# A change to a kernel

A Trainium2 kernel in raw Bass. Each change is traced through the code before it is run; then its result is given, and at the end why.

## The inputs

From the reference program:

~~~python
kernel_name = 'mk_prb_d1_jaxref_r8_938b06'
~~~

The reference program's inputs, by name, type and shape:

~~~text
L0_attn_x: float32 [16, 256, 128]
L0_attn_ln1_w: float32 [128]
L0_attn_ln1_b: float32 [128]
L0_attn_Wqk: float32 [32, 128]
L0_attn_bqk: float32 [32]
L0_attn_Wv: float32 [256, 128]
L0_attn_bv: float32 [256]
L0_attn_Wg: float32 [256, 128]
L0_attn_bg: float32 [256]
L0_attn_Wo: float32 [128, 256]
L0_attn_bo: float32 [128]
L0_attn_ln2_w: float32 [128]
L0_attn_ln2_b: float32 [128]
L0_attn_gamma: float32 [4, 32]
L0_attn_beta: float32 [4, 32]
L0_attn_pos_emb: float32 [65]
L0_ffn_W_r: float32 [128, 128]
L0_ffn_W_k: float32 [128, 128]
L0_ffn_W_v: float32 [128, 128]
L0_ffn_mu_r: float32 [128]
L0_ffn_mu_k: float32 [128]
~~~

## The kernel

This version passes the check below. Parts that the changes do not touch are left out, as marked.

~~~python
from contextlib import ExitStack
import concourse.bass as bass
from concourse import mybir
# ... lines 4 to 9 stand in the diff
D = 128
QK = 32
E = 256
EC = E // P
GROUP = 64
UNIT = 512
NB = UNIT // SEQ
NT = UNIT // P
MAX_REL = 32
EPS = 1e-5
W_QK, W_V, W_G, W_O, W_R, W_K, W_F = 0, 64, 320, 576, 832, 960, 1088
W_ALL = 1216
V_LN1W, V_LN1B, V_MUR, V_MUK, V_BG, V_BQK, V_HEADS = 0, 1, 2, 3, 4, 6, 7
V_ALL = 11
C_ID, C_ROPE, C_HEADEYE, C_MASK, C_SEL, C_SPLIT = 0, 128, 384, 416, 544, 672
C_ALL = 675
def block_kernel(nc, x, weights, vectors, bv, bo, ln2_w, ln2_b, pos_emb, consts, out):
    tokens = x.shape[0] * x.shape[1]
    units = tokens // UNIT
    assert x.shape[1] == SEQ and tokens % UNIT == 0 and units % 2 == 0 and units >= 4
    x_units = x.rearrange("(u b) (t p) d -> u p (b t) d", b=NB, p=P)
    out_units = out.rearrange("(u b) (t p) d -> u p (b t) d", b=NB, p=P)
    scratch = nc.dram_tensor("bias_rows", (GROUP, P), F32, kind="Internal").ap()
    with ExitStack() as ctx:
        def sb(name, shape, dt=F32):
            return ctx.enter_context(nc.sbuf_tensor(name, shape, dt))
        def sem(name):
            return ctx.enter_context(nc.semaphore(name))
        w = sb("w", [P, W_ALL])
        vec = sb("vec", [P, V_ALL])
        cst = sb("cst", [P, C_ALL])
        brow = sb("brow", [P, E + D])
        bhi = sb("bhi", [P, E + D], BF16)
        bmid = sb("bmid", [P, E + D], BF16)
        brest = sb("brest", [P, E + D])
        brest2 = sb("brest2", [P, E + D])
        bsum = sb("bsum", [P, E + D])
        bsum2 = sb("bsum2", [P, E + D])
        bv3 = sb("bv3", [P, 2, E], BF16)
        bo3 = sb("bo3", [P, NT, D], BF16)
        ones = sb("ones", [P, P], BF16)
        ln2w = sb("ln2w", [P, D])
        ln2b = sb("ln2b", [P, D])
        pos = sb("pos", [2 * MAX_REL + 1, 1])
        posb = sb("posb", [2 * MAX_REL + 1, GROUP])
# ... lines 55 to 77 stand in the diff
        kr = sb("kr", [P, UNIT])
        kact = sb("kact", [P, UNIT])
        rt = sb("rt", [P, UNIT])
        ffn = sb("ffn", [P, UNIT])
        xb = sb("xb", [P, NT, D])
# ... lines 83 to 96 stand in the diff
        mv2 = sb("mv2", [P, NT, 2])
        var3 = sb("var3", [P, NT])
        rstd3 = sb("rstd3", [P, NT])
        o1 = sb("o1", [P, NT, D])
        Y = sb("Y", [P, NT, D])
# ... lines 102 to 113 stand in the diff
        biasrow_stored, bias_loaded = sem("biasrow_stored"), sem("bias_loaded")
        x_loaded = [sem(f"x_loaded{p}") for p in range(2)]
# ... lines 116 to 151 stand in the diff
        def _(sp):
# ... lines 153 to 169 stand in the diff
                sp.dma_start(out_units[u], Y[:]).then_inc(y_stored, 16)
            slot(0, 0, True)
            with sp.Fori(0, units // 2 - 2) as j:
                slot(j, 1, True)
                slot(j + 1, 0, True)
            slot(units // 2 - 2, 1, True)
            slot(units // 2 - 1, 0, False)
            slot(units // 2 - 1, 1, False)
            sp.wait_ge(y_stored, 16 * units)
# ... lines 179 to 402 stand in the diff
            act.dma_start(vec[:], vectors).then_inc(vec_loaded, 16)
            act.dma_start(pos[:], pos_emb.unsqueeze(1)).then_inc(pos_loaded, 16)
            act.dma_start(brow[:, 0:E], bv.unsqueeze(0).to_broadcast([P, E])).then_inc(brow_loaded, 16)
            act.dma_start(brow[:, E:E + D], bo.unsqueeze(0).to_broadcast([P, D])).then_inc(brow_loaded, 16)
            act.dma_start(ln2w[:], ln2_w.unsqueeze(0).to_broadcast([P, D])).then_inc(ln2_loaded, 16)
# ... lines 408 to 419 stand in the diff
                               ACT.Identity).then_inc(xnT_ready, 1)
            def silu_qk(n):
# ... lines 422 to 458 stand in the diff
                act.activation(kr[:], p_k, ACT.Relu).then_inc(kr_ready, 1)
                act.wait_ge(r_done, u + 1)
# ... lines 461 to 546 stand in the diff
                if later(u):
                    pe.wait_ge(o1_ready, NT * u)
                for t in range(NT):
                    last = pe.matmul(p_r[:, tile(t)], xr[:].rearrange("p b n -> p (b n)")[:, tile(t)],
                                     w[:, W_R:W_R + D], start=True, stop=True)
# ... lines 552 to 564 stand in the diff
                        pe.matmul(p_att[:, c, tile(t)], v[:, t, c * P:(c + 1) * P], a2[:, t, :],
                                  start=(t == 0), stop=False, skip_group_check=True)
                pe.wait_ge(kact_ready, u + 1)
                for t in range(NT):
                    last = pe.matmul(p_ffn[:, tile(t)], kact[:, tile(t)], wf[:],
                                     start=True, stop=True)
# ... lines 571 to 594 stand in the diff
                          start=True, stop=False, skip_group_check=True)
                pe.wait_ge(gated_ready, EC * (u + 1))
                for t in range(NT):
                    for c in range(EC):
                        last = pe.matmul(p_o[:, tile(t)], gated[:, c, tile(t)],
                                         w[:, W_O + c * D:W_O + (c + 1) * D], start=False,
                                         stop=(c == EC - 1), skip_group_check=True)
                last.then_inc(o_done, 1)
                if more:
                    rotary_heads(u + 1)
                    project_values(u + 1)
            pipeline(pe, first, slot)
def constants():
    import numpy as np
    half = QK // 2
    c = np.zeros((P, C_ALL), np.float32)
    c[:, C_ID:C_ID + P] = np.eye(P)
    inv = np.float32(10000.0) ** (-np.arange(half, dtype=np.float32) / np.float32(half))
    angle = np.arange(SEQ, dtype=np.float32)[None, :] * inv.astype(np.float32)[:, None]
    cos, sin = np.cos(angle.astype(np.float64)), np.sin(angle.astype(np.float64))
    table = np.concatenate([cos, cos, -sin, sin])
    c[:, C_ROPE:C_ROPE + SEQ] = np.concatenate([table, table])
    c[:, C_HEADEYE:C_HEADEYE + QK] = np.tile(np.eye(QK), (4, 1))
    block = np.arange(P) // GROUP
    c[:, C_MASK:C_MASK + P] = np.where(block[:, None] == block[None, :], 0.0, -3e38)
    away = np.minimum(np.abs(np.arange(P) - (GROUP - 1)), MAX_REL)
    c[:, C_SEL:C_SEL + P] = np.arange(P)[:, None] == away[None, :]
    c[0:3, C_SPLIT:C_SPLIT + 3] = np.eye(3)
    return c
def kernel(L0_attn_x, L0_attn_ln1_w, L0_attn_ln1_b, L0_attn_Wqk, L0_attn_bqk, L0_attn_Wv, L0_attn_bv,
           L0_attn_Wg, L0_attn_bg, L0_attn_Wo, L0_attn_bo, L0_attn_ln2_w, L0_attn_ln2_b, L0_attn_gamma,
           L0_attn_beta, L0_attn_pos_emb, L0_ffn_W_r, L0_ffn_W_k, L0_ffn_W_v, L0_ffn_mu_r, L0_ffn_mu_k):
    import numpy as np
    import concourse.bacc as bacc
    from concourse.bass_utils import run_bass_kernel_spmd
    x = np.ascontiguousarray(L0_attn_x)
    half = QK // 2
    swap = np.r_[half:QK, 0:half]
    wo = np.asarray(L0_attn_Wo).T
# ... lines 634 to 637 left out
    vectors[:, V_LN1W] = L0_attn_ln1_w
    vectors[:, V_LN1B] = L0_attn_ln1_b
    vectors[:, V_MUR] = L0_ffn_mu_r
    vectors[:, V_MUK] = L0_ffn_mu_k
    vectors[:, V_BG:V_BG + EC] = np.asarray(L0_attn_bg).reshape(EC, P).T
    bqk, gamma, beta = np.asarray(L0_attn_bqk), np.asarray(L0_attn_gamma), np.asarray(L0_attn_beta)
    vectors[0:2 * QK, V_BQK] = np.concatenate([bqk, bqk[swap]])
# ... lines 645 to 658 left out
~~~

## The check

Each version is built for the chip and then run in the instruction-level simulator with its race detector on. The run must end, and the outputs must be finite and agree with the reference within bounds. A version can fail by a data race, a semaphore race, a deadlock, NaN or inf, wrong values, a read of memory that it has not written, or a refusal by the build. The simulator fills memory that was never written with NaN and refuses most reads of bytes that still belong to an earlier tile.

## Change 1, to the kernel above

~~~diff
--- before.py
+++ after.py
@@ -4,6 +4,7 @@
 ALU = mybir.AluOpType
 ACT = mybir.ActivationFunctionType
 F32 = mybir.dt.float32
+F32R = mybir.dt.float32r
 BF16 = mybir.dt.bfloat16
 P = 128
 SEQ = 256
@@ -55,23 +56,24 @@
         biasrow = sb("biasrow", [GROUP, P])
         bias = sb("bias", [P, P])
         heads = sb("heads", [P, 4 * QK])
-        mhalf = sb("mhalf", [P, NT])
-        eps = sb("eps", [P, NT])
+        mhalf = sb("mhalf", [P, 2, NT])
         wf = sb("wf", [P, D])
+        wn = sb("wn", [P, W_O])
+        whi = sb("whi", [P, W_O], F32R)
+        wlo = sb("wlo", [P, W_O], F32R)
+        ln1b_wide = sb("ln1b_wide", [P, P])
+        pbias = sb("pbias", [P, EC + 1])
         X = [sb(f"X{p}", [P, NT, D]) for p in range(2)]
         st = sb("st", [P, NT, 6])
         mv = sb("mv", [P, NT, 2])
-        var1 = sb("var1", [P, NT])
-        rstd1 = sb("rstd1", [P, NT])
-        var2a = sb("var2a", [P, NT])
-        var2b = sb("var2b", [P, NT])
-        var2 = sb("var2", [P, NT])
-        rstd12a = sb("rstd12a", [P, NT])
-        rstd12 = sb("rstd12", [P, NT])
+        var = sb("var", [P, 2, NT])
+        rstd = sb("rstd", [P, 2, NT])
+        shift1 = sb("shift1", [P, NT])
         xn = sb("xn", [P, NT, D])
         xa = sb("xa", [P, NT, D])
         xnT = sb("xnT", [P, NB, SEQ + 1])
-        xaT = sb("xaT", [P, UNIT])
+        xhi = sb("xhi", [P, UNIT], F32R)
+        xlo = sb("xlo", [P, UNIT], F32R)
         step = sb("step", [P, NB, SEQ])
         xr = sb("xr", [P, NB, SEQ])
         xk = sb("xk", [P, NB, SEQ])
@@ -83,14 +85,13 @@
         rest = sb("rest", [P, UNIT])
         s = sb("s", [2 * QK, UNIT])
         Z = sb("Z", [P, NB, SEQ])
-        q = sb("q", [2 * QK, UNIT])
+        hd = sb("hd", [P, UNIT])
         k = sb("k", [QK, UNIT])
         lk = sb("lk", [P, NT, QK])
         v = sb("v", [P, NT, E])
         g = [sb(f"g{p}", [P, EC, UNIT]) for p in range(2)]
         a1 = sb("a1", [P, NT, P])
         a2 = sb("a2", [P, NT, P])
-        kvT = sb("kvT", [P, NB * EC, QK])
         kv = sb("kv", [2 * QK, NB, E])
         gated = sb("gated", [P, EC, UNIT])
         st2 = sb("st2", [P, NT, 6])
@@ -102,12 +103,13 @@
         ps = ctx.enter_context(nc.psum_tensor("ps", [P, 8, 512], F32))
         ident = cst[:, C_ID:C_ID + P]
         rope = cst[:, C_ROPE:C_ROPE + SEQ]
-        p_lk = p_kvT = p_qk = ps[:, 0, :]
-        p_heads = p_k = p_kv = ps[:, 1, :]
+        p_lk = p_kv = p_qk = ps[:, 0, :]
+        p_heads = p_k = ps[:, 1, :]
         p_r = p_o = ps[:, 2, :]
         p_att = p_v = ps[:, 3:5, :]
         p_scores = p_ffn = ps[:, 5, :]
         p_xn, p_xa = ps[:, 6, :], ps[:, 7, :]
+        p_posrow = ps[0:GROUP, 3, 0:P]
         p_g = ps[:, 6:8, :]
         w_loaded, vec_loaded, cst_loaded = sem("w_loaded"), sem("vec_loaded"), sem("cst_loaded")
         brow_loaded, ln2_loaded, pos_loaded = sem("brow_loaded"), sem("ln2_loaded"), sem("pos_loaded")
@@ -116,36 +118,38 @@
         y_stored = sem("y_stored")
         setup_dve, setup_pe, setup_pool = sem("setup_dve"), sem("setup_pe"), sem("setup_pool")
         split_step = sem("split_step")
-        stats_ready, aggr_ready = sem("stats_ready"), sem("aggr_ready")
-        pool_small = sem("pool_small")
-        rstd1_ready, rstd3_ready = sem("rstd1_ready"), sem("rstd3_ready")
-        xn_ready, xT_done = sem("xn_ready"), sem("xT_done")
-        xaT_ready, xnT_ready = sem("xaT_ready"), sem("xnT_ready")
+        w_split, pbias_done, pbias_ready = sem("w_split"), sem("pbias_done"), sem("pbias_ready")
+        stats_ready, aggr_ready, var_ready = sem("stats_ready"), sem("aggr_ready"), sem("var_ready")
+        rstd_ready, shift1_ready = sem("rstd_ready"), sem("shift1_ready")
+        xa_ready, xn_ready, xT_done = sem("xa_ready"), sem("xn_ready"), sem("xT_done")
+        xhi_ready, xlo_ready, xnT_ready = sem("xhi_ready"), sem("xlo_ready"), sem("xnT_ready")
         step_ready, mix_ready = sem("step_ready"), sem("mix_ready")
         qk_done, s_ready, Z_ready = sem("qk_done"), sem("s_ready"), sem("Z_ready")
         heads_done, lk_done = sem("heads_done"), sem("lk_done")
-        q_ready, lk_ready = sem("q_ready"), sem("lk_ready")
+        heads_ready, lk_ready = sem("heads_ready"), sem("lk_ready")
         g_done, g_ready, v_done, v_ready = sem("g_done"), sem("g_ready"), sem("v_done"), sem("v_ready")
         scores_done, a1_ready, a2_ready = sem("scores_done"), sem("a1_ready"), sem("a2_ready")
         k_done, kr_ready, kact_ready = sem("k_done"), sem("kr_ready"), sem("kact_ready")
         r_done, rt_ready = sem("r_done"), sem("rt_ready")
         ffnv_done, ffn_ready, xb_ready, rest_ready = (
             sem("ffnv_done"), sem("ffn_ready"), sem("xb_ready"), sem("rest_ready"))
-        kvT_done, kvT_ready, kv_done, kv_ready = (
-            sem("kvT_done"), sem("kvT_ready"), sem("kv_done"), sem("kv_ready"))
+        kv_done, kv_ready = sem("kv_done"), sem("kv_ready")
         att_done, gated_ready, o_done = sem("att_done"), sem("gated_ready"), sem("o_done")
-        stats3_ready, aggr3_ready, o1_ready, y_ready = (
-            sem("stats3_ready"), sem("aggr3_ready"), sem("o1_ready"), sem("y_ready"))
+        stats3_ready, aggr3_ready, var3_ready, rstd3_ready, o1_ready, y_ready = (
+            sem("stats3_ready"), sem("aggr3_ready"), sem("var3_ready"), sem("rstd3_ready"),
+            sem("o1_ready"), sem("y_ready"))
         block = ctx.enter_context(nc.Block())
         def later(u):
             return not isinstance(u, int) or u > 0
-        def pipeline(eng, first, slot):
+        def pipeline(eng, first, slot, last=None):
             first()
             slot(0, 0, True)
             with eng.Fori(0, units // 2 - 1) as j:
                 slot(j, 1, True)
                 slot(j + 1, 0, True)
             slot(units // 2 - 1, 1, False)
+            if last:
+                last()
         def following(i, p):
             return (i, 1) if p == 0 else (i + 1, 0)
         @block.sync
@@ -153,17 +157,19 @@
             sp.dma_start(X[0][:], x_units[0]).then_inc(x_loaded[0], 16)
             sp.dma_start(w[:], weights).then_inc(w_loaded, 16)
             sp.dma_start(X[1][:], x_units[1]).then_inc(x_loaded[1], 16)
-            sp.wait_ge(setup_dve, 2)
+            sp.wait_ge(setup_dve, 3)
             sp.dma_start(scratch, biasrow[:]).then_inc(biasrow_stored, 16)
             sp.wait_ge(biasrow_stored, 16)
             skewed = bass.AP(scratch.tensor, GROUP - 1, [[P - 1, GROUP], [1, GROUP]])
-            sp.wait_ge(setup_dve, 3)
+            sp.wait_ge(setup_dve, 4)
             for h in range(P // GROUP):
                 at = slice(h * GROUP, (h + 1) * GROUP)
                 sp.dma_start(bias[at, at], skewed).then_inc(bias_loaded, 16)
             def slot(i, p, load):
                 u = i * 2 + p
                 if load:
+                    sp.wait_ge(xa_ready, u + 1)
+                    sp.wait_ge(xn_ready, u + 1)
                     sp.wait_ge(xb_ready, u + 1)
                     sp.dma_start(X[p][:], x_units[u + 2]).then_inc(x_loaded[p], 16)
                 sp.wait_ge(y_ready, NT * (u + 1))
@@ -179,224 +185,258 @@
         @block.gpsimd
         def _(pool):
             pool.memset(mhalf[:], -0.5).then_inc(setup_pool, 1)
-            pool.memset(eps[:], EPS).then_inc(setup_pool, 1)
             pool.memset(ones[:], 1.0).then_inc(setup_pool, 1)
             for b in range(NB):
                 pool.memset(xnT[:, b, 0:1], 0.0).then_inc(setup_pool, 1)
-            pool.wait_ge(setup_pool, 3 + NB)
+            pool.wait_ge(setup_pool, 2 + NB)
             pool.wait_ge(cst_loaded, 16)
-            def rstds(i, p, n):
-                base = n * 5
-                pool.wait_ge(aggr_ready, NT * (n + 1))
-                pool.tensor_tensor(var1[:], mv[:, :, 1], eps[:], ALU.add).then_inc(pool_small, 1)
-                pool.wait_ge(pool_small, base + 1)
-                if later(n):
+            def rstds(n):
+                pool.wait_ge(var_ready, 2 * (n + 1))
+                if later(n):
+                    pool.wait_ge(xa_ready, n)
                     pool.wait_ge(xn_ready, n)
-                pool.tensor_tensor(rstd1[:], var1[:], mhalf[:], ALU.pow).then_inc(pool_small, 1)
-                pool.wait_ge(pool_small, base + 2)
-                pool.tensor_tensor(var2a[:], rstd1[:], rstd1[:], ALU.mult).then_inc(pool_small, 1)
-                pool.wait_ge(pool_small, base + 3)
-                pool.tensor_tensor(var2b[:], var2a[:], mv[:, :, 1], ALU.mult).then_inc(pool_small, 1)
-                pool.wait_ge(pool_small, base + 4)
-                pool.tensor_tensor(var2[:], var2b[:], eps[:], ALU.add).then_inc(pool_small, 1)
-                pool.wait_ge(pool_small, base + 5)
-                pool.tensor_tensor(rstd12a[:], var2[:], mhalf[:], ALU.pow).then_inc(rstd1_ready, 1)
-                pool.wait_ge(rstd1_ready, 2 * n + 1)
-                pool.tensor_tensor(rstd12[:], rstd12a[:], rstd1[:], ALU.mult).then_inc(rstd1_ready, 1)
-            def rotate(n):
-                pool.wait_ge(s_ready, n + 1)
-                if later(n):
-                    pool.wait_ge(lk_done, n)
+                pool.tensor_tensor(rstd[:], var[:], mhalf[:], ALU.pow).then_inc(rstd_ready, 1)
+            def first():
+                rstds(0)
+            def slot(i, p, more):
+                u = i * 2 + p
+                pool.wait_ge(xnT_ready, u + 1)
+                if later(u):
+                    pool.wait_ge(mix_ready, 2 * u)
+                pool.tensor_tensor(step[:], xnT[:, :, 1:SEQ + 1], xnT[:, :, 0:SEQ],
+                                   ALU.subtract).then_inc(step_ready, 1)
+                if more:
+                    rstds(u + 1)
+                pool.wait_ge(s_ready, u + 1)
+                if later(u):
+                    pool.wait_ge(heads_done, u)
                 pool.tensor_tensor(Z[0:2 * QK, :, :], s[:].rearrange("p (b n) -> p b n", b=NB),
                                    rope[0:2 * QK, :].unsqueeze(1).to_broadcast([2 * QK, NB, SEQ]),
                                    ALU.mult).then_inc(Z_ready, 1)
-            def shift(n):
-                pool.wait_ge(xnT_ready, n + 1)
-                if later(n):
-                    pool.wait_ge(mix_ready, 2 * n)
-                pool.tensor_tensor(step[:], xnT[:, :, 1:SEQ + 1], xnT[:, :, 0:SEQ],
-                                   ALU.subtract).then_inc(step_ready, 1)
-            def first():
-                rstds(0, 0, 0)
-                rotate(0)
-                shift(0)
-            def slot(i, p, more):
-                u = i * 2 + p
-                if more:
-                    rstds(i, p, u + 1)
-                pool.wait_ge(kr_ready, u + 1)
-                if later(u):
-                    pool.wait_ge(ffnv_done, u)
-                pool.tensor_tensor(kact[:], kr[:], kr[:], ALU.mult).then_inc(kact_ready, 1)
                 pool.wait_ge(ln2_loaded, 32)
                 pool.wait_ge(x_loaded[p], 16 * (i + 1))
                 if later(u):
                     pool.wait_ge(rest_ready, u)
                 pool.tensor_tensor(xb[:], X[p][:], ln2b[:].unsqueeze(1).to_broadcast([P, NT, D]),
                                    ALU.add).then_inc(xb_ready, 1)
+                if later(u):
+                    rstd3s(u - 1)
+                pool.wait_ge(kr_ready, u + 1)
+                if later(u):
+                    pool.wait_ge(ffnv_done, u)
+                pool.tensor_tensor(kact[:], kr[:], kr[:], ALU.mult).then_inc(kact_ready, 1)
                 pool.wait_ge(ffn_ready, u + 1)
                 pool.wait_ge(xb_ready, u + 1)
                 if later(u):
                     pool.wait_ge(y_ready, NT * u)
                 pool.tensor_tensor(rest[:], ffn[:], xb[:].rearrange("p t d -> p (t d)"),
                                    ALU.add).then_inc(rest_ready, 1)
-                if more:
-                    rotate(u + 1)
-                    shift(u + 1)
-                pool.wait_ge(aggr3_ready, NT * (u + 1))
-                pool.tensor_tensor(var3[:], mv2[:, :, 1], eps[:], ALU.add).then_inc(rstd3_ready, 1)
-                pool.wait_ge(rstd3_ready, 2 * u + 1)
-                if later(u):
-                    pool.wait_ge(y_ready, NT * u)
-                pool.tensor_tensor(rstd3[:], var3[:], mhalf[:], ALU.pow).then_inc(rstd3_ready, 1)
-            pipeline(pool, first, slot)
+            def rstd3s(n):
+                pool.wait_ge(var3_ready, n + 1)
+                if later(n):
+                    pool.wait_ge(y_ready, NT * n)
+                pool.tensor_tensor(rstd3[:], var3[:], mhalf[:, 0, :], ALU.pow).then_inc(rstd3_ready, 1)
+            def last():
+                rstd3s(units - 1)
+            pipeline(pool, first, slot, last)
         @block.vector
         def _(dve):
             def put(ins, n):
                 ins.then_inc(split_step, 1)
                 dve.wait_ge(split_step, n)
-            def biases():
+            def split_weights():
+                dve.wait_ge(w_loaded, 16)
+                dve.tensor_scalar(wn[:], w[:, 0:W_O], vec[:, V_LN1W:V_LN1W + 1], None, ALU.mult
+                                  ).then_inc(w_split, 1)
+                dve.wait_ge(w_split, 1)
+                dve.tensor_copy(whi[:], wn[:]).then_inc(w_split, 1)
+                dve.wait_ge(w_split, 2)
+                dve.tensor_tensor(wlo[:], wn[:], whi[:].bitcast(F32), ALU.subtract
+                                  ).then_inc(w_split, 1)
+            def column_biases():
+                dve.wait_ge(pbias_done, 1)
+                dve.tensor_tensor(pbias[:], vec[:, V_BG:V_BG + EC + 1], p_scores[:, E:E + EC + 1],
+                                  ALU.add).then_inc(pbias_ready, 1)
+            def row_biases():
                 dve.wait_ge(brow_loaded, 32)
-                put(dve.tensor_copy(bhi[:], brow[:]), 1)
-                put(dve.tensor_tensor(brest[:], brow[:], bhi[:], ALU.subtract), 2)
-                put(dve.tensor_copy(bmid[:], brest[:]), 3)
-                put(dve.tensor_tensor(brest2[:], brest[:], bmid[:], ALU.subtract), 4)
+                put(dve.tensor_tensor(brow[:, 0:E], brow[:, 0:E], p_scores[:, 0:E], ALU.add), 1)
+                put(dve.tensor_copy(bhi[:], brow[:]), 2)
+                put(dve.tensor_tensor(brest[:], brow[:], bhi[:], ALU.subtract), 3)
+                put(dve.tensor_copy(bmid[:], brest[:]), 4)
+                put(dve.tensor_tensor(brest2[:], brest[:], bmid[:], ALU.subtract), 5)
                 split = cst[:, C_SPLIT:C_SPLIT + 3]
-                put(dve.tensor_scalar(bsum[:], bhi[:], split[:, 0:1], None, ALU.mult), 5)
+                put(dve.tensor_scalar(bsum[:], bhi[:], split[:, 0:1], None, ALU.mult), 6)
                 put(dve.scalar_tensor_tensor(out=bsum2[:], in0=bmid[:], scalar=split[:, 1:2],
-                                             in1=bsum[:], op0=ALU.mult, op1=ALU.add), 6)
+                                             in1=bsum[:], op0=ALU.mult, op1=ALU.add), 7)
                 put(dve.scalar_tensor_tensor(out=bsum[:], in0=brest2[:], scalar=split[:, 2:3],
-                                             in1=bsum2[:], op0=ALU.mult, op1=ALU.add), 7)
+                                             in1=bsum2[:], op0=ALU.mult, op1=ALU.add), 8)
                 dve.tensor_copy(bv3[:], bsum[:, 0:E].unsqueeze(1).to_broadcast([P, 2, E])
                                 ).then_inc(setup_dve, 1)
-                dve.wait_ge(w_loaded, 16)
-                dve.tensor_scalar(wf[:], w[:, W_F:W_F + D], 0.5, None, ALU.mult).then_inc(setup_dve, 1)
                 dve.tensor_copy(bo3[:], bsum[:, E:E + D].unsqueeze(1).to_broadcast([P, NT, D])
                                 ).then_inc(setup_dve, 1)
+                dve.tensor_scalar(wf[:], w[:, W_F:W_F + D], 0.5, None, ALU.mult).then_inc(setup_dve, 1)
             def head_matrix():
-                dve.wait_ge(cst_loaded, 16)
-                dve.wait_ge(vec_loaded, 16)
                 for h in range(4):
                     dve.tensor_scalar(heads[:, h * QK:(h + 1) * QK], cst[:, C_HEADEYE:C_HEADEYE + QK],
                                       vec[:, V_HEADS + h:V_HEADS + h + 1], None, ALU.mult
                                       ).then_inc(setup_dve, 1)
                 for b in range(NB):
                     dve.tensor_copy(Z[2 * QK:P, b, :], rope[2 * QK:P, :]).then_inc(setup_dve, 1)
-            def position_bias():
+            def wide_columns():
+                dve.wait_ge(cst_loaded, 16)
+                dve.wait_ge(vec_loaded, 16)
+                dve.tensor_scalar(ln1b_wide[:], cst[:, C_ID:C_ID + P], 0.0,
+                                  vec[:, V_LN1B:V_LN1B + 1], ALU.mult, ALU.add).then_inc(setup_dve, 1)
                 dve.wait_ge(pos_loaded, 16)
                 dve.tensor_scalar(posb[:], cst[0:2 * MAX_REL + 1, C_ID:C_ID + GROUP], 0.0,
                                   pos[:, 0:1], ALU.mult, ALU.add).then_inc(setup_dve, 1)
+            def position_bias():
                 dve.wait_ge(setup_pe, 1)
-                dve.tensor_copy(biasrow[:], p_scores[0:GROUP, 0:P]).then_inc(setup_dve, 1)
+                dve.tensor_copy(biasrow[:], p_posrow).then_inc(setup_dve, 1)
                 dve.tensor_copy(bias[:], cst[:, C_MASK:C_MASK + P]).then_inc(setup_dve, 1)
             def stats(i, p, n):
                 dve.wait_ge(x_loaded[p], 16 * (i + 1))
                 for t in range(NT):
                     dve.bn_stats(st[:, t, :], X[p][:, t, :]).then_inc(stats_ready, 1)
-            def aggregate():
+            def variances(n):
                 for t in range(NT):
                     dve.bn_aggr(mv[:, t, :], st[:, t, :]).then_inc(aggr_ready, 1)
-            def norm(p, n):
-                dve.wait_ge(rstd1_ready, 2 * (n + 1))
+                dve.wait_ge(aggr_ready, NT * (n + 1))
+                dve.tensor_scalar(var[:, 0, :], mv[:, :, 1], EPS, None, ALU.add
+                                  ).then_inc(var_ready, 1)
+                dve.tensor_scalar(var[:, 1, :], mv[:, :, 1], 1.0 + EPS, EPS * EPS, ALU.mult, ALU.add
+                                  ).then_inc(var_ready, 1)
+            def shift(n):
+                dve.wait_ge(rstd_ready, n + 1)
+                if later(n):
+                    dve.wait_ge(xn_ready, n)
+                dve.scalar_tensor_tensor(out=shift1[:], in0=mv[:, :, 0], scalar=-1.0,
+                                         in1=rstd[:, 0, :], op0=ALU.mult, op1=ALU.mult
+                                         ).then_inc(shift1_ready, 1)
+            def norm_twice(p, n):
+                dve.wait_ge(rstd_ready, n + 1)
                 if later(n):
                     dve.wait_ge(xT_done, n)
                 for t in range(NT):
-                    dve.tensor_scalar(xa[:, t, :], X[p][:, t, :], mv[:, t, 0:1], rstd12[:, t:t + 1],
-                                      ALU.subtract, ALU.mult)
-                for t in range(NT):
-                    last = dve.tensor_scalar(xn[:, t, :], X[p][:, t, :], mv[:, t, 0:1],
-                                             rstd1[:, t:t + 1], ALU.subtract, ALU.mult)
-                last.then_inc(xn_ready, 1)
-            def mix(n):
-                dve.wait_ge(step_ready, n + 1)
-                if later(n):
-                    dve.wait_ge(r_done, n)
-                for dst, mu in ((xk, V_MUK), (xr, V_MUR)):
-                    dve.scalar_tensor_tensor(out=dst[:], in0=step[:], scalar=vec[:, mu:mu + 1],
-                                             in1=xnT[:, :, 0:SEQ], op0=ALU.mult, op1=ALU.add
-                                             ).then_inc(mix_ready, 1)
+                    last = dve.tensor_scalar(xa[:, t, :], X[p][:, t, :], mv[:, t, 0:1],
+                                             rstd[:, 1, t:t + 1], ALU.subtract, ALU.mult)
+                last.then_inc(xa_ready, 1)
+            def low_part(n):
+                dve.wait_ge(xhi_ready, n + 1)
+                if later(n):
+                    dve.wait_ge(v_done, 2 * n)
+                dve.tensor_tensor(xlo[:], p_xa, xhi[:].bitcast(F32), ALU.subtract
+                                  ).then_inc(xlo_ready, 1)
+            def mix(dst, mu):
+                dve.scalar_tensor_tensor(out=dst[:], in0=step[:], scalar=vec[:, mu:mu + 1],
+                                         in1=xnT[:, :, 0:SEQ], op0=ALU.mult, op1=ALU.add
+                                         ).then_inc(mix_ready, 1)
             def linear_keys(n):
                 dve.wait_ge(lk_done, n + 1)
                 if later(n):
-                    dve.wait_ge(kvT_done, n)
+                    dve.wait_ge(kv_done, n)
                 dve.tensor_copy(lk[:].rearrange("p t d -> p (t d)"), p_lk[:, 0:NT * QK]
                                 ).then_inc(lk_ready, 1)
+            def gate(p, n):
+                for c in range(EC):
+                    dve.wait_ge(g_ready, EC * n + c + 1)
+                    if later(n):
+                        dve.wait_ge(o_done, n)
+                    dve.wait_ge(att_done, EC * n + c + 1)
+                    dve.tensor_tensor(gated[:, c, :], p_att[:, c, :], g[p][:, c, :], ALU.mult
+                                      ).then_inc(gated_ready, 1)
+            def out_norm(n):
+                dve.wait_ge(o_done, n + 1)
+                for t in range(NT):
+                    dve.bn_stats(st2[:, t, :], p_o[:, t * D:(t + 1) * D]).then_inc(stats3_ready, 1)
+            def out_variances(n):
+                for t in range(NT):
+                    dve.bn_aggr(mv2[:, t, :], st2[:, t, :]).then_inc(aggr3_ready, 1)
+                dve.wait_ge(aggr3_ready, NT * (n + 1))
+                dve.tensor_scalar(var3[:], mv2[:, :, 1], EPS, None, ALU.add).then_inc(var3_ready, 1)
+                for t in range(NT):
+                    dve.scalar_tensor_tensor(out=o1[:, t, :], in0=p_o[:, t * D:(t + 1) * D],
+                                             scalar=mv2[:, t, 0:1], in1=ln2w[:],
+                                             op0=ALU.subtract, op1=ALU.mult).then_inc(o1_ready, 1)
+            def output(n):
+                dve.wait_ge(o1_ready, NT * (n + 1))
+                dve.wait_ge(rest_ready, n + 1)
+                if later(n):
+                    dve.wait_ge(y_stored, 16 * n)
+                dve.wait_ge(rstd3_ready, n + 1)
+                for t in range(NT):
+                    dve.scalar_tensor_tensor(out=Y[:, t, :], in0=o1[:, t, :],
+                                             scalar=rstd3[:, t:t + 1], in1=rest[:, t * D:(t + 1) * D],
+                                             op0=ALU.mult, op1=ALU.add).then_inc(y_ready, 1)
             def first():
                 stats(0, 0, 0)
                 dve.wait_ge(stats_ready, NT)
-                aggregate()
+                variances(0)
+                wide_columns()
+                norm_twice(0, 0)
+                shift(0)
+                split_weights()
+                column_biases()
+                low_part(0)
+                head_matrix()
                 position_bias()
-                head_matrix()
-                biases()
-                norm(0, 0)
-                mix(0)
-                linear_keys(0)
+                row_biases()
             def slot(i, p, more):
                 u = i * 2 + p
                 if more:
                     ni, np_ = following(i, p)
                     stats(ni, np_, u + 1)
+                if later(u):
+                    gate(1 - p, u - 1)
                 if more:
                     dve.wait_ge(stats_ready, NT * (u + 2))
+                if later(u):
+                    dve.wait_ge(r_done, u)
+                dve.wait_ge(step_ready, u + 1)
+                mix(xk, V_MUK)
+                if more:
+                    variances(u + 1)
+                if later(u):
+                    dve.wait_ge(ln2_loaded, 32)
+                    out_norm(u - 1)
+                    dve.wait_ge(stats3_ready, NT * u)
+                mix(xr, V_MUR)
+                if later(u):
+                    out_variances(u - 1)
+                if more:
+                    shift(u + 1)
                 dve.wait_ge(bias_loaded, 32)
                 dve.wait_ge(scores_done, u + 1)
                 dve.scalar_tensor_tensor(out=a1[:], in0=p_scores.rearrange("p (t j) -> p t j", t=NT),
                                          scalar=1.0 / GROUP,
                                          in1=bias[:].unsqueeze(1).to_broadcast([P, NT, P]),
                                          op0=ALU.mult, op1=ALU.add).then_inc(a1_ready, 1)
-                if more:
-                    aggregate()
+                linear_keys(u)
+                if later(u):
+                    dve.wait_ge(att_done, EC * u)
                 dve.wait_ge(a1_ready, u + 1)
-                if later(u):
-                    dve.wait_ge(att_done, 2 * u)
                 dve.scalar_tensor_tensor(out=a2[:], in0=a1[:], scalar=0.0, in1=a1[:],
                                          op0=ALU.max, op1=ALU.mult).then_inc(a2_ready, 1)
-                if more:
-                    norm(np_, u + 1)
-                dve.wait_ge(kvT_done, u + 1)
-                if later(u):
-                    dve.wait_ge(kv_done, u)
-                dve.tensor_copy(kvT[:].rearrange("p c d -> p (c d)"), p_kvT[:, 0:NB * EC * QK]
-                                ).then_inc(kvT_ready, 1)
+                if later(u):
+                    output(u - 1)
+                if more:
+                    norm_twice(np_, u + 1)
+                dve.wait_ge(rt_ready, u + 1)
+                if later(u):
+                    dve.wait_ge(rest_ready, u)
                 dve.wait_ge(ffnv_done, u + 1)
-                dve.wait_ge(rt_ready, u + 1)
-                if later(u):
-                    dve.wait_ge(rest_ready, u)
                 dve.scalar_tensor_tensor(out=ffn[:], in0=rt[:], scalar=1.0, in1=p_ffn,
                                          op0=ALU.add, op1=ALU.mult).then_inc(ffn_ready, 1)
-                for c in range(EC):
-                    dve.wait_ge(att_done, 2 * u + c + 1)
-                    dve.wait_ge(g_ready, EC * u + c + 1)
-                    if later(u):
-                        dve.wait_ge(o_done, u)
-                    dve.tensor_tensor(gated[:, c, :], p_att[:, c, :], g[p][:, c, :], ALU.mult
-                                      ).then_inc(gated_ready, 1)
-                if more:
-                    mix(u + 1)
-                dve.wait_ge(o_done, u + 1)
-                for t in range(NT):
-                    dve.bn_stats(st2[:, t, :], p_o[:, t * D:(t + 1) * D]).then_inc(stats3_ready, 1)
-                dve.wait_ge(stats3_ready, NT * (u + 1))
-                if more:
-                    linear_keys(u + 1)
-                for t in range(NT):
-                    dve.bn_aggr(mv2[:, t, :], st2[:, t, :]).then_inc(aggr3_ready, 1)
-                dve.wait_ge(ln2_loaded, 32)
-                dve.wait_ge(aggr3_ready, NT * (u + 1))
-                for t in range(NT):
-                    dve.scalar_tensor_tensor(out=o1[:, t, :], in0=p_o[:, t * D:(t + 1) * D],
-                                             scalar=mv2[:, t, 0:1], in1=ln2w[:],
-                                             op0=ALU.subtract, op1=ALU.mult).then_inc(o1_ready, 1)
-                dve.wait_ge(rstd3_ready, 2 * (u + 1))
-                dve.wait_ge(rest_ready, u + 1)
-                if later(u):
-                    dve.wait_ge(y_stored, 16 * u)
-                for t in range(NT):
-                    dve.wait_ge(o1_ready, NT * u + t + 1)
-                    dve.scalar_tensor_tensor(out=Y[:, t, :], in0=o1[:, t, :],
-                                             scalar=rstd3[:, t:t + 1], in1=rest[:, t * D:(t + 1) * D],
-                                             op0=ALU.mult, op1=ALU.add).then_inc(y_ready, 1)
-            pipeline(dve, first, slot)
+                if more:
+                    low_part(u + 1)
+            def last():
+                n = units - 1
+                gate(n % 2, n)
+                out_norm(n)
+                dve.wait_ge(stats3_ready, NT * units)
+                out_variances(n)
+                output(n)
+            pipeline(dve, first, slot, last)
         @block.scalar
         def _(act):
             act.dma_start(cst[:], consts).then_inc(cst_loaded, 16)
@@ -408,12 +448,19 @@
             act.dma_start(ln2b[:], ln2_b.unsqueeze(0).to_broadcast([P, D])).then_inc(ln2_loaded, 16)
             def column(c, rows=P):
                 return vec[0:rows, c:c + 1]
+            def norm(p, n):
+                act.wait_ge(shift1_ready, n + 1)
+                if later(n):
+                    act.wait_ge(xT_done, n)
+                for t in range(NT):
+                    last = act.activation(xn[:, t, :], X[p][:, t, :], ACT.Identity,
+                                          bias=shift1[:, t:t + 1], scale=rstd[:, 0, t:t + 1])
+                last.then_inc(xn_ready, 1)
             def transposed(n):
+                if later(n):
+                    act.wait_ge(v_done, 2 * n)
                 act.wait_ge(xT_done, n + 1)
-                if later(n):
-                    act.wait_ge(v_done, n)
-                act.activation(xaT[:], p_xa, ACT.Identity, bias=column(V_LN1B), scale=column(V_LN1W)
-                               ).then_inc(xaT_ready, 1)
+                act.activation(xhi[:], p_xa, ACT.Identity).then_inc(xhi_ready, 1)
                 if later(n):
                     act.wait_ge(mix_ready, 2 * n)
                 act.activation(xnT[:, :, 1:SEQ + 1], p_xn.rearrange("p (b n) -> p b n", b=NB),
@@ -422,37 +469,42 @@
                 act.wait_ge(qk_done, n + 1)
                 if later(n):
                     act.wait_ge(Z_ready, n)
-                act.activation(s[:], p_qk[0:2 * QK, :], ACT.Silu, bias=column(V_BQK, 2 * QK)
+                act.activation(s[:], p_qk[0:2 * QK, :], ACT.Silu, bias=pbias[0:2 * QK, EC:EC + 1]
                                ).then_inc(s_ready, 1)
             def silu_gate(p, n):
                 for c in range(EC):
                     act.wait_ge(g_done, EC * n + c + 1)
                     if c == 0 and later(n) and later(n - 1):
                         act.wait_ge(gated_ready, EC * (n - 1))
-                    act.activation(g[p][:, c, :], p_g[:, c, :], ACT.Silu, bias=column(V_BG + c)
+                    act.activation(g[p][:, c, :], p_g[:, c, :], ACT.Silu, bias=pbias[:, c:c + 1]
                                    ).then_inc(g_ready, 1)
-            def queries_keys(n):
+            def move_heads(n):
                 act.wait_ge(heads_done, n + 1)
                 if later(n):
-                    act.wait_ge(att_done, 2 * n)
-                act.activation(k[:], p_heads[2 * QK:3 * QK, :], ACT.Identity).then_inc(q_ready, 1)
-                act.activation(q[:], p_heads[0:2 * QK, :], ACT.Identity).then_inc(q_ready, 1)
+                    act.wait_ge(att_done, EC * n)
+                act.activation(hd[:], p_heads, ACT.Identity).then_inc(heads_ready, 1)
+                act.activation(k[:], p_heads[2 * QK:3 * QK, :], ACT.Identity).then_inc(heads_ready, 1)
             def silu_values(n):
                 for h in range(2):
-                    act.wait_ge(v_done, n + 1)
+                    act.wait_ge(v_done, 2 * n + h + 1)
                     if later(n):
                         act.wait_ge(att_done, 2 * n)
                     act.activation(v[:, 2 * h:2 * h + 2, :].rearrange("p t e -> p (t e)"),
                                    p_v[:, h, :], ACT.Silu).then_inc(v_ready, 1)
             def first():
-                act.wait_ge(vec_loaded, 16)
+                norm(0, 0)
                 transposed(0)
+                act.wait_ge(pbias_ready, 1)
                 silu_qk(0)
                 silu_gate(0, 0)
-                queries_keys(0)
+                move_heads(0)
                 silu_values(0)
             def slot(i, p, more):
                 u = i * 2 + p
+                if more:
+                    ni, np_ = following(i, p)
+                    act.wait_ge(x_loaded[np_], 16 * (ni + 1))
+                    norm(np_, u + 1)
                 act.wait_ge(k_done, u + 1)
                 if later(u):
                     act.wait_ge(kact_ready, u)
@@ -461,86 +513,107 @@
                 if later(u):
                     act.wait_ge(ffn_ready, u)
                 act.activation(rt[:], p_r, ACT.Tanh, scale=0.5).then_inc(rt_ready, 1)
+                act.wait_ge(kv_done, u + 1)
+                if later(u):
+                    act.wait_ge(att_done, EC * u)
+                for b in range(NB):
+                    act.activation(kv[QK:2 * QK, b, :], p_kv[b * QK:(b + 1) * QK, 0:E],
+                                   ACT.Identity, scale=1.0 / SEQ).then_inc(kv_ready, 1)
                 if more:
                     transposed(u + 1)
-                act.wait_ge(kv_done, u + 1)
-                if later(u):
-                    act.wait_ge(att_done, 2 * u)
-                act.activation(kv[QK:2 * QK, :, :].rearrange("p b e -> p (b e)"), p_kv[0:QK, :],
-                               ACT.Identity, scale=1.0 / SEQ).then_inc(kv_ready, 1)
-                if more:
                     silu_qk(u + 1)
                     silu_gate(1 - p, u + 1)
-                    queries_keys(u + 1)
+                    move_heads(u + 1)
                     silu_values(u + 1)
             pipeline(act, first, slot)
         @block.tensor
         def _(pe):
             pe.wait_ge(cst_loaded, 16)
-            pe.wait_ge(setup_dve, 1)
-            pe.matmul(p_scores[0:GROUP, 0:P], posb[:], cst[0:2 * MAX_REL + 1, C_SEL:C_SEL + P],
+            pe.wait_ge(setup_dve, 2)
+            pe.matmul(p_posrow, posb[:], cst[0:2 * MAX_REL + 1, C_SEL:C_SEL + P],
                       start=True, stop=True).then_inc(setup_pe, 1)
+            def ln1_biases():
+                pe.wait_ge(w_loaded, 16)
+                b = vec[:, V_LN1B:V_LN1B + 1]
+                pe.matmul(p_scores[:, 0:E], ln1b_wide[:], w[:, W_V:W_V + E], start=True, stop=True)
+                for c in range(EC):
+                    pe.matmul(p_scores[:, E + c:E + c + 1], w[:, W_G + c * P:W_G + (c + 1) * P], b,
+                              start=True, stop=True)
+                pe.matmul(p_scores[:, E + EC:E + EC + 1], w[:, W_QK:W_QK + P], b,
+                          start=True, stop=True).then_inc(pbias_done, 1)
             def tile(t):
                 return slice(t * P, (t + 1) * P)
             def transposes(n):
+                if later(n):
+                    pe.wait_ge(g_ready, EC * n)
+                pe.wait_ge(xa_ready, n + 1)
+                for t in range(NT):
+                    pe.transpose(p_xa[:, tile(t)], xa[:, t, :], ident)
                 pe.wait_ge(xn_ready, n + 1)
-                if later(n):
-                    pe.wait_ge(g_ready, EC * n)
-                for t in range(NT):
-                    pe.transpose(p_xa[:, tile(t)], xa[:, t, :], ident)
                 for t in range(NT):
                     last = pe.transpose(p_xn[:, tile(t)], xn[:, t, :], ident)
                 last.then_inc(xT_done, 1)
+            def project(dst, at):
+                pe.matmul(dst, whi[:, at:at + P], xhi[:], start=True, stop=False)
+                pe.matmul(dst, wlo[:, at:at + P], xhi[:], start=False, stop=False)
+                return pe.matmul(dst, whi[:, at:at + P], xlo[:], start=False, stop=True)
             def project_qk(n):
-                pe.wait_ge(xaT_ready, n + 1)
-                if later(n):
-                    pe.wait_ge(kvT_ready, n)
-                pe.matmul(p_qk[0:2 * QK, :], w[:, W_QK:W_QK + 2 * QK], xaT[:], start=True, stop=True
-                          ).then_inc(qk_done, 1)
+                pe.wait_ge(xlo_ready, n + 1)
+                if later(n):
+                    pe.wait_ge(kv_ready, NB * n)
+                project(p_qk, W_QK).then_inc(qk_done, 1)
             def project_gate(n):
                 pe.wait_ge(xnT_ready, n + 1)
                 for c in range(EC):
-                    pe.matmul(p_g[:, c, :], w[:, W_G + c * P:W_G + (c + 1) * P], xaT[:],
-                              start=True, stop=True).then_inc(g_done, 1)
+                    project(p_g[:, c, :], W_G + c * P).then_inc(g_done, 1)
             def rotary_heads(n):
+                if later(n):
+                    pe.wait_ge(kr_ready, n)
                 pe.wait_ge(Z_ready, n + 1)
-                z = Z[:].rearrange("p b n -> p (b n)")
-                if later(n):
-                    pe.wait_ge(kv_ready, n)
-                pe.matmul(p_heads, heads[:], z, start=True, stop=True).then_inc(heads_done, 1)
-                for t in range(NT):
-                    last = pe.matmul(p_lk[:, t * QK:(t + 1) * QK], z[:, tile(t)],
-                                     heads[:, 3 * QK:4 * QK], start=True, stop=True)
-                last.then_inc(lk_done, 1)
+                pe.matmul(p_heads, heads[:], Z[:].rearrange("p b n -> p (b n)"), start=True, stop=True
+                          ).then_inc(heads_done, 1)
             def project_values(n):
                 if later(n):
                     pe.wait_ge(gated_ready, EC * n)
+                wv = slice(W_V, W_V + E)
                 for h in range(2):
                     pe.matmul(p_v[:, h, :], ones[:], bv3[:].rearrange("p a e -> p (a e)"),
                               start=True, stop=False, skip_group_check=True)
                     for t in range(2):
-                        last = pe.matmul(p_v[:, h, t * E:(t + 1) * E], xaT[:, tile(2 * h + t)],
-                                         w[:, W_V:W_V + E], start=False, stop=True,
+                        x = tile(2 * h + t)
+                        dst = p_v[:, h, t * E:(t + 1) * E]
+                        pe.matmul(dst, xhi[:, x], whi[:, wv], start=False, stop=False,
+                                  skip_group_check=True)
+                        pe.matmul(dst, xhi[:, x], wlo[:, wv], start=False, stop=False,
+                                  skip_group_check=True)
+                        last = pe.matmul(dst, xlo[:, x], whi[:, wv], start=False, stop=True,
                                          skip_group_check=True)
-                last.then_inc(v_done, 1)
+                    last.then_inc(v_done, 1)
+            def linear_keys(n):
+                for t in range(NT):
+                    last = pe.transpose(p_lk[:, t * QK:(t + 1) * QK], hd[3 * QK:P, tile(t)],
+                                        cst[3 * QK:P, C_ID + 3 * QK:C_ID + P])
+                last.then_inc(lk_done, 1)
             def first():
                 transposes(0)
-                pe.wait_ge(w_loaded, 16)
+                ln1_biases()
+                pe.wait_ge(w_split, 3)
                 project_qk(0)
                 project_gate(0)
-                pe.wait_ge(setup_dve, 10 + NB)
-                pe.wait_ge(setup_pool, 3 + NB)
+                pe.wait_ge(setup_dve, 11 + NB)
+                pe.wait_ge(setup_pool, 2 + NB)
                 rotary_heads(0)
                 project_values(0)
             def slot(i, p, more):
                 u = i * 2 + p
-                pe.wait_ge(q_ready, 2 * (u + 1))
                 if later(u):
                     pe.wait_ge(ffn_ready, u)
-                for t in range(NT):
-                    last = pe.matmul(p_scores[:, tile(t)], k[0:QK, tile(t)], q[0:QK, tile(t)],
+                pe.wait_ge(heads_ready, 2 * (u + 1))
+                for t in range(NT):
+                    last = pe.matmul(p_scores[:, tile(t)], k[0:QK, tile(t)], hd[0:QK, tile(t)],
                                      start=True, stop=True)
                 last.then_inc(scores_done, 1)
+                linear_keys(u)
                 pe.wait_ge(mix_ready, 2 * (u + 1))
                 pe.matmul(p_k, w[:, W_K:W_K + D], xk[:].rearrange("p b n -> p (b n)"),
                           start=True, stop=True).then_inc(k_done, 1)
@@ -552,13 +625,11 @@
                 last.then_inc(r_done, 1)
                 pe.wait_ge(v_ready, 2 * (u + 1))
                 pe.wait_ge(lk_ready, u + 1)
-                for b in range(NB):
-                    for c in range(EC):
-                        at = (b * EC + c) * QK
-                        for t in range(2):
-                            last = pe.matmul(p_kvT[:, at:at + QK], v[:, 2 * b + t, c * P:(c + 1) * P],
-                                             lk[:, 2 * b + t, :], start=(t == 0), stop=(t == 1))
-                last.then_inc(kvT_done, 1)
+                for t in range(2):
+                    for b in range(NB):
+                        last = pe.matmul(p_kv[b * QK:(b + 1) * QK, 0:E], lk[:, 2 * b + t, :],
+                                         v[:, 2 * b + t, :], start=(t == 0), stop=(t == 1))
+                last.then_inc(kv_done, 1)
                 pe.wait_ge(a2_ready, u + 1)
                 for c in range(EC):
                     for t in range(NT):
@@ -571,24 +642,16 @@
                 last.then_inc(ffnv_done, 1)
                 if more:
                     transposes(u + 1)
-                pe.wait_ge(kvT_ready, u + 1)
-                pe.wait_ge(kr_ready, u + 1)
-                for b in range(NB):
-                    for c in range(EC):
-                        last = pe.transpose(p_kv[0:QK, b * E + c * P:b * E + (c + 1) * P],
-                                            kvT[:, b * EC + c, :], ident)
-                last.then_inc(kv_done, 1)
-                if more:
-                    project_qk(u + 1)
-                pe.wait_ge(kv_ready, u + 1)
+                pe.wait_ge(kv_ready, NB * (u + 1))
                 for c in range(EC):
                     for b in range(NB):
                         last = pe.matmul(p_att[:, c, b * SEQ:(b + 1) * SEQ],
                                          kv[QK:2 * QK, b, c * P:(c + 1) * P],
-                                         q[QK:2 * QK, b * SEQ:(b + 1) * SEQ],
+                                         hd[QK:2 * QK, b * SEQ:(b + 1) * SEQ],
                                          start=False, stop=True, skip_group_check=True)
                     last.then_inc(att_done, 1)
                 if more:
+                    project_qk(u + 1)
                     project_gate(u + 1)
                 pe.wait_ge(rt_ready, u + 1)
                 pe.matmul(p_o, ones[:], bo3[:].rearrange("p t d -> p (t d)"),
~~~

### Trace

**Step 1. The hunks in order.**
- Declarations: adds `F32R`; `mhalf` becomes `[P, 2, NT]`; adds `wn`, `whi`, `wlo`, `ln1b_wide`, `pbias`, `var`, `rstd`, `shift1`, `xhi`, `xlo` and `hd`; drops `eps`, `q`, `kvT`, `xaT` and the small Pool buffers.
- PSUM names: `p_kv` moves to bank 0, and `p_posrow` is `ps[0:GROUP, 3, 0:P]` in bank 3.
- Semaphores: `w_split`, `pbias_*`, `var_ready`, `xa_ready`, `xhi_ready`, `xlo_ready`, `heads_ready` and others; `pipeline` gains `last`.
- Sync: the waits on `setup_dve` go from 2 and 3 to 3 and 4; reloads of `X` also wait on `xa_ready` and `xn_ready`.
- Pool: reordered, one `pow` for both rstds, `rstd3s` one unit late.
- Vector: weight split, LN1 bias folding, a new `first()` order, gate and output one unit late.
- Scalar: `norm`, `xhi`, `move_heads`, and `kv` evacuated in two pieces.
- Tensor: `ln1_biases`, three-term `project`, `linear_keys` by transpose, direct `p_kv`.

**Step 2. Pool setup.** The increments are `mhalf` 1, `ones` 1 and two `xnT` columns, 4 in all. The waits `2 + NB` ask for 4. This closes.

**Step 3. Scratch path, producers of `setup_dve`.** `first()` on the Vector engine is read as `variances, wide_columns, norm_twice, shift, split_weights, column_biases, low_part, head_matrix, position_bias, row_biases`. Counted by hand:
- `wide_columns`: `ln1b_wide` gives 1, `posb` gives 2.
- `head_matrix`: four `heads` pieces give 3, 4, 5, 6; two `Z` copies give 7, 8.
- `position_bias`: `biasrow` gives 9, `bias` gives 10.
- `row_biases`: `bv3` 11, `bo3` 12, `wf` 13.

The Tensor wait `setup_dve, 11 + NB` is 13, so it covers everything. Its first wait, 2, covers `posb` and `ln1b_wide`.

**Step 4. Scratch path, consumers.** Does value 3 mean that `biasrow` is written? The sync queue has:
`sp.wait_ge(setup_dve, 3)` and then `sp.dma_start(scratch, biasrow[:])`.
Value 3 comes from the first `heads` piece. `dve.tensor_copy(biasrow[:], p_posrow)` is the increment to 9. Between them stand three more `heads` pieces, two `Z` copies and `dve.wait_ge(setup_pe, 1)`. No other sync wait covers the write: what precedes are plain DMA issues. The store may therefore read `biasrow` before or during the copy, and the write has no edge from the DMA either. The two accesses are unordered.

**Step 5. The second half of that path.** `sp.wait_ge(setup_dve, 4)` is met by the second `heads` piece. The `skewed` loads into `bias[at, at]` then have no order with `dve.tensor_copy(bias[:], cst[:, C_MASK:C_MASK + P])`, the increment to 10. The Vector engine waits on `bias_loaded` only in `slot`, after the copy. Both are writes to the same bytes, so the mask could erase the loaded bias or be overwritten by it. In the old code `posb` gave 1, `biasrow` 2 and `bias` 3, before `head_matrix`. New waits of 3 and 4 would suit `position_bias` directly after `wide_columns`, not after `head_matrix`.

**Step 6. Do the bytes arrive as NaN first?** The store's wait is met six Vector instructions before the write of `biasrow` completes. The Trainium skill's page "DMA: Bandwidth & Descriptors" gives a DMA a fixed cost near 2 µs and about 0.6 µs to the first byte on the sync path. The short Vector operations can fall inside that window. So a stale NaN read is possible, while the missing order exists on every timing.

**Step 7. Bank 3 and bank 5 at setup.** `p_posrow` is read by `position_bias`; `project_values(0)` writes bank 3 only after 13. `ln1_biases` writes bank 5; `row_biases` reads it before 13, and the first scores come later through `heads_ready`. Both are ordered.

**Step 8. Weight split and fp32r operands.** `w_split` goes 1, 2, 3 with waits 1 and 2, and Tensor waits 3. `xhi` is written by Scalar, and `low_part` waits `xhi_ready` before reading it. `xlo` waits `v_done, 2 * n`, and `v_done` is now incremented twice a unit. `low_part` has one PSUM input, `p_xa`, and one SBUF input, which is legal.

**Step 9. Bank 0.** `linear_keys(u)` writes `p_lk` after `heads_ready`, which follows `Z_ready` and so `s_ready`. The `p_kv` matmuls wait for `lk_ready`. Their open groups use partitions 0–31 and 32–63, separate quadrants; the skill's page "PSUM — Partial Sum Buffer" says groups in different quadrants of a bank are independent. `project_qk(u + 1)` runs after `kv_ready, NB * (u + 1)`. The transposes of `hd[96:128]` use an identity slice on the same partitions.

**Step 10. Rstds and statistics.** For unit 1, Pool waits `var_ready` 4, then `xa_ready` 1 and `xn_ready` 1, before overwriting `rstd`. `shift(1)` waits `rstd_ready` 2 and `xn_ready` 1. `variances(1)` overwrites `mv` after `norm_twice(0)` and `shift(0)`, behind the Vector engine's wait for `stats_ready` 8, whose last increments come after both on the same queue. The `X` reload waits for all readers: `xa_ready`, `xn_ready`, `xb_ready`.

**Step 11. Cycle search.** Unit 1: `gate(0)` needs `att_done`, which needs `kv_ready` and `a2_ready` of unit 0, both earlier. `mix(xk)` needs `step_ready` 2, issued by Pool at the slot's start from `xnT_ready` 2. `output(0)` needs `rstd3_ready` 1, which Pool issues after `xb`, before `kact`. `last()` drains unit `units - 1`. No cycle shows.

**Step 12. Weighing.** The fault is met at setup: the sync queue's counts 3 and 4 are reached by `heads` pieces. The unordered `biasrow` read against the Vector write holds on every schedule, and the `bias` double write follows. A report as a read of unwritten memory, or as NaN, is the next likely form. The forecast is a data race on `biasrow`.

Verdict before the run: it fails with a data race (chance of passing: 12 in 100).

### Result

The version failed with a data race.

~~~text
RaceCondition: Single-core race (core 0)
READ(biasrow) without proper synchronization with prior op WRITE(biasrow) which is DVE instruction #29, but this READ is only synchronized with DVE instructions through #23. The current op is SDMA packets on HWDGE queue of SP (qSPDynamicHW) engines 0,1,2,3,4,5,6,7,8,9,10,11,12,13,14,15 (#3 on engine 0).
Prior Instruction I-321 : DVE TensorCopy wait:S[setup_pe]>=1 out=[dt.float32@biasrow_set:[[128, 64], [1, 128]]] in=[dt.float32@ps_set+1536:[[4096, 64], [1, 128]]]  update:S[setup_dve]++1
Current Instruction I-56 :  SP DMACopy wait:S[setup_dve]>=3 out=[dt.float32@bias_rows_set:[[128, 64], [1, 128]]] in=[dt.float32@biasrow_set:[[128, 64], [1, 128]]] queue=qSPDynamicHW mode=Copy oob_is_err=True cce_op=AluOpType.bypass single_packet=False ant_dge_precooked=False  update:S[biasrow_stored]+=16
~~~

## Trying a fix

Steps 3 to 5 already found this fault. I-56, the sync engine's store, waits `setup_dve` >= 3 and covers the Vector engine only through #23, a `heads` piece, whereas I-321 writes `biasrow` as #29. Placing `position_bias()` before `head_matrix()` makes 3 and 4 mean `biasrow` and `bias`.

~~~diff
--- before.py
+++ after.py
@@ -379,6 +379,6 @@
                 column_biases()
                 low_part(0)
+                position_bias()
                 head_matrix()
-                position_bias()
                 row_biases()
             def slot(i, p, more):
~~~

After `wide_columns` gives 2, `biasrow` gives 3 and `bias` gives 4, so both sync waits cover their writes, and the mask copy precedes the skewed loads. The total stays 13, as Tensor expects. `setup_pe` needs only count 2, so the move closes no cycle. The remaining risk is a second fault hidden by this one, in the operands at partition 96 or in the two open groups of bank 0. Chance of passing: 82 in 100.

The patched version passed the check.

The run confirms that the patched order passes the simulator's check; the patched version was not run on a chip. The patch cures the fault: one move gives both sync waits their producers, so the `bias` copy is mended too, though no run tested that pair alone. Nothing of the change is given up, and the wait on `setup_pe` holds nothing new back, since `column_biases()` already waits for a later Tensor matmul. Both risks named in the forecast did not show.

## Why change 1 failed

The rule that decides the case comes from the code and the message: a wait on a shared semaphore orders only the increments that its count covers. The passing kernel was protected because its waits for 2 and 3 fell on `biasrow` and `bias`. The Trainium skill's overview says engines run in parallel and synchronize only through semaphores, so a chip could also store an unwritten `biasrow` and produce a wrong bias (not run).

The trace in hindsight. The forecast before the first run was right. Steps 3 and 4 decided it and hold. The result settles the doubt of step 6 in favour of the race being met first. Step 5's second fault, the `bias` mask copy against the skewed loads, stands in the failing code though the message does not name it; the patched version removes it with the same move. The failed run stopped in setup, so it does not test steps 9 to 11. The patched version, which keeps those lines, does so for the simulator.

To carry over. When blocks that increment one shared setup semaphore are reordered, recount in issue order which instruction makes each awaited value, for every waiting queue including the DMA issuer. The final total can be right while the intermediate waits name the wrong producer.
